# A change to a kernel

A Trainium2 kernel in raw Bass. Each change is traced through the code before it is run; then its result is given, and at the end why.

## The inputs

The reference program's inputs, by name, type and shape:

~~~text
x: float32 [8, 512, 256]
ctx_1024: float32 [8, 512, 256]
L0_attn_ln1_w: float32 [256]
L0_attn_ln1_b: float32 [256]
L0_attn_Wq: float32 [256, 256]
L0_attn_Wk: float32 [256, 256]
L0_attn_Wv: float32 [256, 256]
L0_attn_Wg: float32 [256, 256]
L0_attn_Wgk1: float32 [256, 16]
L0_attn_Wgk2: float32 [16, 256]
L0_attn_bgk2: float32 [256]
L0_attn_rms_w: float32 [64]
L0_attn_Wo: float32 [256, 256]
L0_attn_ln2_w: float32 [256]
L0_attn_ln2_b: float32 [256]
L0_attn_W1: float32 [256, 768]
L0_attn_b1: float32 [768]
L0_attn_W2: float32 [768, 256]
L0_attn_b2: float32 [256]
L0_xattn_wq_w: float32 [256, 256]
L0_xattn_wq_b: float32 [256]
L0_xattn_wk_w: float32 [256, 256]
L0_xattn_wk_b: float32 [256]
L0_xattn_wv_w: float32 [256, 256]
L0_xattn_wv_b: float32 [256]
L0_xattn_wo_w: float32 [256, 256]
L0_xattn_wo_b: float32 [256]
L0_ffn_gate_w: float32 [9, 256]
L0_ffn_dyn_gate_w: float32 [8, 128, 256]
L0_ffn_dyn_up_w: float32 [8, 128, 256]
L0_ffn_dyn_down_w: float32 [8, 256, 128]
L0_ffn_sh_gate_w: float32 [1, 512, 256]
L0_ffn_sh_up_w: float32 [1, 512, 256]
L0_ffn_sh_down_w: float32 [1, 256, 512]
L1_attn_norm_w: float32 [256]
L1_attn_in_proj_w: float32 [1288, 256]
L1_attn_conv_w: float32 [512, 4]
L1_attn_conv_b: float32 [512]
L1_attn_A_log: float32 [8]
L1_attn_D: float32 [8]
L1_attn_dt_bias: float32 [8]
L1_attn_out_proj_w: float32 [256, 512]
L1_xattn_T_field: float32 [32, 32, 16, 16]
L1_xattn_Wq_w: float32 [256, 256]
L1_xattn_Wq_b: float32 [256]
L1_xattn_Wo_w: float32 [256, 256]
L1_xattn_Wo_b: float32 [256]
L1_xattn_proj_w: float32 [24, 64]
L1_xattn_proj_b: float32 [24]
L1_xattn_geo_w: float32 [4]
L1_xattn_temperature: float32 []
L1_ffn_w_gate: int32 [768, 256]
L1_ffn_w_up: int32 [768, 256]
L1_ffn_w_down: int32 [256, 768]
~~~

## The kernel

This version passes the check below. Parts that the changes do not touch are left out, as marked.

~~~python
from contextlib import ExitStack
import concourse.bass as bass
from concourse import mybir
F32 = mybir.dt.float32
F32R = mybir.dt.float32r
I32 = mybir.dt.int32
U32 = mybir.dt.uint32
ALU = mybir.AluOpType
ACT = mybir.ActivationFunctionType
AX = mybir.AxisListType.X
PI = 3.141592653589793
TURN_HI = 6.28125
TURN_LO = 2 * PI - TURN_HI
ROUND = 12582912.0
P = 128
B, T, D = 8, 512, 256
NT = T // P
DC = D // P
# ... lines 19 to 21 left out
NE, TOPK, CAP, TOP_P, JITTER = 8, 4, 640, 0.75, 0.1
SHF = 4
MH, MN = 8, 128
MF = 4
SUB = 32
NSUB = P // SUB
HID = 768
HF = HID // P
# ... lines 30 to 32 left out
def f3(v, c):
    return v.rearrange("p (c n) -> p c n", c=c)
def flat(v):
    return v.rearrange("p a n -> p (a n)")
def over(v, n):
    return v.unsqueeze(2).to_broadcast([v.shape[0], v.shape[1], n])
def times(v, n):
    return v.unsqueeze(1).to_broadcast([v.shape[0], n, v.shape[1]])
# ... lines 41 to 62 left out
class Stage:
    def __init__(self, nc, ctx, label, psum, pool, rings=None):
        self.nc, self.ctx, self.label, self.psum = nc, ctx, label, psum
        self.pool, self.sems, self.place = pool, {}, {}
        self.rings = rings or {"short": psum[0:REGIONS], "long": psum[REGIONS:]}
# ... lines 68 to 71 left out
    def sb(self, name, shape, dt=F32):
        return self.ctx.enter_context(self.nc.sbuf_tensor(f"{self.label}_{name}", [P] + shape, dt))
    def sem(self, name):
        if name not in self.sems:
            self.sems[name] = self.pool.take(f"{self.label}_{name}", name.startswith(self.alone))
        return self.sems[name]
    def claim(self, name, ring="short"):
        n, i = divmod(self.turn[ring], len(self.rings[ring]))
        self.turn[ring] += 1
        self.place[name] = (ring, i, n)
        if n:
            self.nc.tensor.wait_ge(self.emptying(name), n)
        return self.region(name)
    def region(self, name):
        ring, i, _ = self.place[name]
        return self.rings[ring][i]
    def filling(self, name):
        return self.ring_sems.sem("psum_full_{}{}".format(*self.place[name]))
    def emptying(self, name):
        return self.ring_sems.sem("psum_free_{}{}".format(*self.place[name]))
    def full(self, name):
        return self.filling(name), self.place[name][2] + 1
    def emptied(self, name):
        return self.emptying(name), self.place[name][2] + 1
# ... lines 96 to 103 left out
def feature_major(st, name, w, col, rhs, tiles=2, m=P, kc=DC):
    o = st.claim(name)
    for i in range(tiles):
        for c in range(kc):
            last = st.nc.tensor.matmul(o[0:m, i, :], w[:, c, col + i * P:col + i * P + m], rhs[:, c, :],
                                       start=c == 0, stop=c == kc - 1)
    last.then_inc(st.filling(name), 1)
def token_major(st, name, lhs, w, kc=DC, base=0):
    o = flat(st.claim(name)[:])
    for t in range(NT):
        for c in range(kc):
            last = st.nc.tensor.matmul(o[:, t * D:t * D + D], lhs[:, base + c, t * P:t * P + P], w[:, base + c, :],
                                       start=c == 0, stop=c == kc - 1)
    last.then_inc(st.filling(name), 1)
class Norm:
    def __init__(self, st, s):
        self.st, self.s = st, s
# ... lines 121 to 129 left out
        nc, st, s = self.st.nc, self.st, self.s
# ... lines 131 to 147 left out
    def apply(self, dve, src, dst, rms=False):
        nc, st, s = self.st.nc, self.st, self.s
        dve.wait_ge(st.sem(f"rstd{s}"), self.asked)
        for t in range(NT):
            if rms:
                last = nc.vector.tensor_scalar(dst[:, t, :], src[:, t, :], self.rstd[:, t:t + 1], None, ALU.mult)
            else:
                last = nc.vector.tensor_scalar(dst[:, t, :], src[:, t, :], self.mv[:, t, 0:1],
                                               self.rstd[:, t:t + 1], ALU.subtract, ALU.mult)
        return last
    def gpsimd(self, pool, nth, neg_half, eps):
        nc, st, s = self.st.nc, self.st, self.s
# ... lines 160 to 173 left out
def copy_xT(st, act, name, xT, w=None, bias=None):
    act.wait_ge(*st.full(name))
    o = st.region(name)
    for c in range(DC):
        if w is None:
            last = st.nc.scalar.activation(xT[:, c, :], o[:, c, :], ACT.Copy)
        else:
            last = st.nc.scalar.activation(xT[:, c, :], o[:, c, :], ACT.Identity, scale=w[:, c:c + 1],
                                           bias=0.0 if bias is None else bias[:, c:c + 1])
    last.then_inc(st.emptying(name), 1)
def gla_layer(nc, A, K, psum, x_in, x_out, weights, SLOTS):
    weights, = weights
    with ExitStack() as ctx:
        st = Stage(nc, ctx, "gla", psum, K["sems"])
        ident, tri = K["ident"], K["tri"]
        wq, wk, wv, wg, wo, wgk1, wgk2, w1, w2 = (weights[n] for n in
                                                  ("Wq", "Wk", "Wv", "Wg", "Wo", "Wgk1", "Wgk2", "W1", "W2"))
        bufs = []
        for s in range(2):
            Z = {}
            for name in ("x", "xn", "res"):
                Z[name] = st.sb(f"{name}{s}", [NT, D])
# ... lines 196 to 199 left out
            Z["q"], Z["sg"], Z["v"] = f3(at(0, 1024), DC), f3(at(4, 1024), DC), f3(at(8, 1024), NT)
            Z["k"] = f3(at(12, 1024), DC)
            Z["L"], Z["z"], Z["E1"], Z["Eq"] = at(16, 1024), at(20, 1024), at(24, 1024), at(28, 1024)
            Z["kp"], o = [], 32 * 256
            for i in range(NSUB):
                n = SUB * (i + 1)
                Z["kp"].append(ar[:, o:o + 8 * n].rearrange("p (a n) -> p a n", a=8))
                o += 8 * n
            Z["lowT"] = Z["kp"][3][:, 0:4, :].rearrange("p a n -> p (a n)")
            Z["kdec"], Z["kdT"] = at(12, 1024), f3(at(20, 1024), DC)
            Z["osb"], Z["osq"], Z["og"] = at(0, 1024), at(12, 1024), f3(at(16, 1024), DC)
            Z["hid"], Z["hid2"] = f3(at(0, 3072), HF), f3(at(12, 3072), HF)
            Z["eT"], Z["eF"], Z["orms"] = st.sb(f"eT{s}", [8]), st.sb(f"eF{s}", [8]), st.sb(f"orms{s}", [16])
            Z["Hs"] = st.sb(f"Hs{s}", [NT - 1, DC, P])
            Z["ats"] = st.sb(f"ats{s}", [2, 2, DC, P])
            Z["qd"] = st.sb("qd0", [2 * DC * T])[:] if s == 0 else K["rooms"][1][:, 2048:2048 + 2 * DC * T]
            Z["qd"] = Z["qd"].rearrange("p (a h n) -> p a h n", h=2, n=SUB)
            bufs.append(Z)
        norms = {n: Norm(st, n) for n in ("first", "second", "last")}
        def order():
            yield "first", 0, 0
            yield "first", 0, 1
            yield "xT", 0, 0
# ... lines 223 to 262 stand in the diff
                yield "scores", c, 3
                yield "xT", c + 1, 0
                yield "o", c, 2
                yield "o", c, 3
                yield "last", b, 2
        work = [(what, b, i) for what, b, i in order() if 0 <= b < B]
        with nc.Block() as block:
            @block.tensor
            def _(pe):
                mm, tr = nc.tensor.matmul, nc.tensor.transpose
                pe.wait_ge(K["made"], 2)
                pe.wait_ge(st.sem("cleared"), REGIONS + 1)
                for what, b, i in work:
# ... lines 276 to 297 left out
                    elif what == "v":
                        token_major(st, f"v{b}", Z["xT"], wv)
                    elif what == "kdT":
                        pe.wait_ge(st.sem("kdec"), b + 1)
                        o = st.claim(f"kdT{b}")
                        for c in range(DC):
                            for t in range(NT):
                                last = tr(o[:, c, t * P:t * P + P], f3(Z["kdec"], 8)[:, c * NT + t, :], ident[:])
                        last.then_inc(st.filling(f"kdT{b}"), 1)
                    elif what == "dh":
# ... lines 308 to 310 left out
                        o = st.claim(f"dh{b}_{i}")
# ... lines 312 to 314 left out
                        last.then_inc(st.filling(f"dh{b}_{i}"), 1)
                    elif what == "scores":
# ... lines 317 to 319 left out
                        for j in range(NSUB):
                            n = SUB * (j + 1)
                            for c in range(DC):
                                last = mm(o[0:n, c, :, j * SUB:j * SUB + SUB], Z["kp"][j][:, c * NT + i, :],
                                          Z["qd"][:, (c * NT + i) * NSUB + j, :, :], start=True, stop=True)
                        last.then_inc(st.filling(f"at{b}_{i}"), 1)
                    elif what == "o":
                        if i == 0:
                            st.claim(f"o{b}", ring="long")
                        else:
                            pe.wait_ge(*st.emptied(f"dh{b}_{i - 1}"))
                        pe.wait_ge(*st.emptied(f"at{b}_{i}"))
                        oo, E1 = flat(st.region(f"o{b}")[:]), f3(Z["E1"], DC)
                        for c in range(DC):
                            if i:
                                mm(oo[:, i * D + c * P:i * D + c * P + P], E1[:, c, i * P:i * P + P],
                                   Z["Hs"][:, i - 1, c, :], start=True, stop=False)
                            for h in (2 * c, 2 * c + 1):
                                last = mm(oo[:, i * D + 64 * h:i * D + 64 * h + 64], Z["ats"][:, i % 2, h % 2, c, :],
                                          Z["v"][:, i, 64 * h:64 * h + 64], start=i == 0, stop=i == 0 or h == 2 * c + 1)
                        last.then_inc(st.sem("o_part") if i < NT - 1 else st.filling(f"o{b}"), 1)
                    elif what == "onT":
                        pe.wait_ge(st.sem("on"), b + 1)
                        transposes(st, pe, f"onT{b}", Z["xn"], ident[:])
                    elif what == "attn":
                        pe.wait_ge(*st.emptied(f"onT{b}"))
                        if b == 0:
                            weights.arrive(pe)
                        token_major(st, f"attn{b}", Z["og"], wo)
                    elif what == "xT2":
                        pe.wait_ge(st.sem("xn2"), b + 1)
                        transposes(st, pe, f"xT2_{b}", Z["xn"], ident[:])
                    elif what == "mlp":
# ... lines 353 to 360 stand in the diff
                    sp.dma_start(bufs[b % 2]["x"][:], tokens(x_in, b)).then_inc(st.sem(f"x_in{b % 2}"), 16)
                load(0)
                weights.load(sp, A)
                load(1)
                K["next_weights"][0].load(sp, A)
                K["later_consts"](sp)
                sp.wait_ge(*K["later_consts_in"])
                for what, b, i in work:
                    if what == "xT2" and b + 2 < B:
                        sp.wait_ge(st.sem("xn2"), b + 1)
                        sp.wait_ge(st.sem("res"), b + 1)
# ... lines 372 to 377 left out
            def _(act):
# ... lines 379 to 382 left out
                act.wait_ge(*K["first_consts_in"])
                for what, b, i in work:
# ... lines 385 to 391 left out
                    elif what == "q":
# ... lines 393 to 395 left out
                        A_(Z["q"], st.region(f"q{b}")[:], ACT.Copy, scale=64 ** -0.5).then_inc(st.emptying(f"q{b}"), 1)
# ... lines 397 to 399 left out
                    elif what == "z":
                        act.wait_ge(*st.full(f"z{b}"))
                        o, z = st.region(f"z{b}"), f3(Z["z"], DC)
# ... lines 403 to 405 left out
                    elif what == "g":
                        act.wait_ge(*st.full(f"g{b}"))
                        A_(Z["sg"], st.region(f"g{b}")[:], ACT.Silu).then_inc(st.emptying(f"g{b}"), 1)
                    elif what == "soft":
                        act.wait_ge(st.sem("z_abs"), b + 1)
                        A_(Z["z"], Z["z"], ACT.Exp, scale=-1.0).then_inc(st.sem("act_step"), 1)
                        act.wait_ge(st.sem("act_step"), nth())
                        A_(Z["z"], Z["z"], ACT.Ln, bias=1.0).then_inc(st.sem("softplus"), 1)
                    elif what == "v":
                        act.wait_ge(*st.full(f"v{b}"))
                        A_(Z["v"], flat(st.region(f"v{b}")[:]).rearrange("p (t n) -> p t n", t=NT), ACT.Copy).then_inc(
# ... lines 417 to 427 stand in the diff
                        A_(Z["osq"], o, ACT.Square).then_inc(st.sem("o_sq"), 1)
                        A_(Z["osb"], o, ACT.Copy).then_inc(st.emptying(f"o{b}"), 1)
                    elif what == "xT2":
                        copy_xT(st, act, f"xT2_{b}", Z["xT"], ln2w, ln2b)
                    elif what == "mlp":
                        act.wait_ge(*st.full(f"mlp{b}_{i}"))
                        o, hid = st.region(f"mlp{b}_{i}"), Z["hid"]
                        A_(hid[:, 2 * i, :], o[:, 0, :], ACT.Identity, bias=b1[:, 2 * i:2 * i + 1])
                        A_(hid[:, 2 * i + 1, :], o[:, 1, :], ACT.Identity, bias=b1[:, 2 * i + 1:2 * i + 2]).then_inc(
                            st.emptying(f"mlp{b}_{i}"), 1)
                    elif what == "leaky":
                        act.wait_ge(st.sem("leaky"), HF // 2 * b + i + 1)
                        h = Z["hid2"][:, 2 * i:2 * i + 2, :]
                        A_(h, h, ACT.Square).then_inc(st.sem("hid"), 1)
            @block.vector
            def _(dve):
                V = nc.vector
                TT, TS, STT = V.tensor_tensor, V.tensor_scalar, V.scalar_tensor_tensor
                nth = counter()
                bgk2, rmsw, resetting = K["bgk2"], K["rms_w"], K["chunk_mask"]
                def step(ins):
                    ins.then_inc(st.sem("dve_step"), 1)
                    dve.wait_ge(st.sem("dve_step"), nth())
                for region in psum:
                    V.memset(region[:], 0.0).then_inc(st.sem("cleared"), 1)
                for what, b, i in work:
                    Z = bufs[b % 2]
                    if what == "first" and i == 0:
# ... lines 456 to 466 stand in the diff
                        if b >= 2:
# ... lines 468 to 508 stand in the diff
                        for h in range(2):
                            rows = slice(64 * h, 64 * h + 64)
                            TT(Z["qd"][rows, :, h, :], Eq[rows, :, :], q[rows, :, :], ALU.mult)
                        TT(Z["E1"], Z["E1"], flat(Z["q"]), ALU.mult).then_inc(st.sem("qdec"), 1)
                    elif what == "kdT":
                        dve.wait_ge(*st.full(f"kdT{b}"))
                        V.tensor_copy(Z["kdT"], st.region(f"kdT{b}")[:]).then_inc(st.emptying(f"kdT{b}"), 1)
                    elif what == "dh":
                        dve.wait_ge(*st.full(f"dh{b}_{i}"))
                        o, Hs, eT = st.region(f"dh{b}_{i}"), Z["Hs"], Z["eT"]
                        for c in range(DC):
# ... lines 520 to 526 left out
                        last.then_inc(st.emptying(f"dh{b}_{i}"), 1)
                        dve.wait_ge(*st.emptied(f"dh{b}_{i}"))
                    elif what == "scores":
# ... lines 530 to 533 left out
                        causal = tri[:].bitcast(U32).unsqueeze(1).unsqueeze(1).to_broadcast([P, 2, DC, P])
# ... lines 535 to 537 left out
                    elif what == "square":
                        dve.wait_ge(st.sem("o_sq"), b + 1)
                        V.tensor_reduce(Z["orms"][:], f3(Z["osq"], 16), AX, ALU.add).then_inc(st.sem("o_ms"), 1)
                    elif what == "normed":
                        dve.wait_ge(st.sem("o_rms"), b + 1)
                        dve.wait_ge(*st.emptied(f"o{b}"))
                        TT(f3(flat(Z["xn"][:]), 16), f3(Z["osb"], 16), over(Z["orms"][:], 64), ALU.mult).then_inc(
# ... lines 545 to 550 left out
                    elif what == "attn":
                        dve.wait_ge(*st.full(f"attn{b}"))
                        dve.wait_ge(st.sem("biased"), b + 1)
                        TT(flat(Z["x"][:]), flat(Z["x"][:]), flat(st.region(f"attn{b}")[:]), ALU.add).then_inc(
# ... lines 555 to 561 left out
                    elif what == "leaky":
                        dve.wait_ge(*st.emptied(f"mlp{b}_{i}"))
                        h = Z["hid"][:, 2 * i:2 * i + 2, :]
                        STT(Z["hid2"][:, 2 * i:2 * i + 2, :], h, 0.01, h, ALU.mult, ALU.max).then_inc(
                            st.sem("leaky"), 1)
                    elif what == "last" and i == 0:
                        dve.wait_ge(*st.full(f"out{b}"))
                        dve.wait_ge(st.sem("res"), b + 1)
                        TT(flat(Z["res"][:]), flat(Z["res"][:]), flat(st.region(f"out{b}")[:]), ALU.add).then_inc(
# ... lines 571 to 575 left out
                        norms["last"].apply(dve, Z["res"], Z["res"]).then_inc(st.sem("x_out"), 1)
            @block.gpsimd
            def _(pool):
                G = nc.gpsimd
                nth, made = counter(), counter()
                def make(ins):
                    ins.then_inc(K["made"], 1)
                    pool.wait_ge(K["made"], made())
# ... lines 584 to 594 left out
                for what, b, i in work:
                    Z = bufs[b % 2]
                    if what == "first" and i == 0:
                        norms["first"].gpsimd(pool, nth, K["neg_half"], 1e-5)
# ... lines 599 to 610 left out
def xattn_layer(nc, A, K, psum, x_in, x_out, weights, SLOTS):
    weights, = weights
    with ExitStack() as ctx:
        st = Stage(nc, ctx, "xattn", psum, K["sems"], {"short": psum[0:REGIONS], "pv": [psum[REGIONS][:, 0, :]],
                                                       "rows": [psum[REGIONS][:, 1, :]]})
# ... lines 616 to 620 left out
        xs = [st.sb(f"x{i}", [NT, D]) for i in range(XS)]
# ... lines 622 to 628 left out
        o_T, attn, attnT = st.sb("o_T", [2, T]), st.sb("attn", [NT, D]), st.sb("attnT", [DC, T])
        recip = st.sb("recip", [NT, 4])
        q_bias, out_bias, v_bias = st.sb("q_bias", [DC]), st.sb("out_bias", [D]), o_T[:, :, 0:P]
        row = st.sb("row", [T], F32R)
        norm = Norm(st, 0)
        def ring(n):
            return n % RING
        def stacked(n):
            return st.sem(f"stack{ring(n)}"), 192 * (n // RING + 1)
# ... lines 638 to 648 left out
        with nc.Block() as block:
            @block.tensor
            def _(pe):
                mm, tr = nc.tensor.matmul, nc.tensor.transpose
                def by_keys(v):
# ... lines 654 to 657 left out
                    for r in range(2):
                        rows = slice(64 * r, 64 * r + 49)
                        last = mm(o[:, r, :], ks[rows, ring(n), a, j * P:j * P + P], qs[rows, ring(n), a, :],
                                  start=True, stop=True)
                    last.then_inc(st.filling(f"k{v}"), 1)
                def by_queries(u):
# ... lines 664 to 667 left out
                    for r in range(2):
                        rows = slice(64 * r, 64 * r + 48)
                        last = mm(o[:, r, :], qs[rows, ring(n), a, t * P:t * P + P], ks[rows, ring(n), a, :],
                                  start=True, stop=True)
                    last.then_inc(st.filling(f"q{u}"), 1)
                def values(p):
                    n, j = divmod(p, NT)
                    b, qd = divmod(n, XQ)
                    if j == 0:
                        st.claim(f"pv{n}", ring="pv")
# ... lines 678 to 689 left out
                def top_rows(n):
                    pe.wait_ge(*st.emptied(f"q{STEPS * n + STEPS - 1}"))
                    o = st.claim(f"top{n}", ring="rows")
# ... lines 693 to 695 left out
                def out_tokens(n):
                    pe.wait_ge(*st.emptied(f"pv{n}"))
                    o = st.claim(f"o{n}", ring="rows")
# ... lines 699 to 702 left out
                for u in steps:
# ... lines 704 to 719 left out
                    if (b := starts(u, KEYS)) is not None:
                        pe.wait_ge(st.sem(f"ctx_in{b % 2}"), 16 * (b // 2 + 1))
                        feature_major(st, f"kp{b}", wk, 0, ctxTs[b % 2])
# ... lines 723 to 727 left out
                    if (b := starts(u, VALUES)) is not None:
                        token_major(st, f"v{b}", ctxTs[b % 2], wv)
                        if b == 0:
                            pe.wait_ge(st.sem("v_bias"), 1)
                            o = st.claim("bias_rows", ring="rows")
                            for c in range(DC):
                                last = mm(o[:, 0:D], v_bias[:, c, :], wo[:, c, :], start=c == 0, stop=c == DC - 1)
# ... lines 735 to 738 left out
                    if (b := ends(u, OUT)) is not None:
                        pe.wait_ge(*st.emptied(f"attnT{b}"))
                        token_major(st, f"out{b}", attnT, wo)
            @block.sync
            def _(sp):
# ... lines 744 to 751 left out
                def stack(n):
# ... lines 753 to 755 left out
                    if qd == 0:
                        sp.wait_ge(*st.emptied(f"kp{b}"))
# ... lines 758 to 779 left out
                for r in range(2):
                    at = 48 + 64 * r
                    sp.dma_start(ks[at:at + 1, :, :, :].rearrange("p i a n -> p (i a) n").bitcast(F32),
                                 row[0:1, :].bitcast(F32).unsqueeze(1).to_broadcast([1, 2 * RING, T])).then_inc(
# ... lines 784 to 800 left out
            def _(act):
                A_ = nc.scalar.activation
                def exps(v):
# ... lines 804 to 811 left out
                    A_(probs[:, p % 3, a, :, :], st.region(f"k{v}")[:], ACT.Exp).then_inc(st.emptying(f"k{v}"), 1)
# ... lines 813 to 821 left out
                for u in steps:
# ... lines 823 to 825 left out
                    if u % STEPS == 1 and STEPS < u <= LAST + 1:
# ... lines 827 to 830 left out
                        A_(mxT[0:4, n % 2, :], st.region(f"top{n}")[0:4, :], ACT.Copy, scale=-1.0).then_inc(
# ... lines 832 to 862 left out
            def _(dve):
# ... lines 864 to 908 left out
                for u in steps:
# ... lines 910 to 918 left out
                    if starts(u, VALUES) == 0:
                        dve.wait_ge(*st.full("bias_rows"))
                        V.tensor_tensor(out_bias[:], st.region("bias_rows")[:, 0:D], K["xwo_b"], ALU.add).then_inc(
                            st.emptying("bias_rows"), 1)
                    if (b := ends(u, OUT)) is not None:
                        x = xs[b % XS]
                        dve.wait_ge(*st.full(f"out{b}"))
                        dve.wait_ge(st.sem("biased"), b + 1)
                        o = st.region(f"out{b}")
                        V.tensor_tensor(flat(x[:]), flat(x[:]), flat(o[:]), ALU.add).then_inc(st.emptying(f"out{b}"), 1)
# ... lines 929 to 934 left out
            def _(pool):
                nth = counter()
                for u in steps:
                    if (b := starts(u, XT)) is not None:
# ... lines 939 to 941 left out
                        nc.gpsimd.tensor_tensor(x[:], x[:], times(out_bias[:], NT), ALU.add).then_inc(
                            st.sem("biased"), 1)
# ... lines 944 to 946 left out
def moe_layer(nc, A, K, psum, x_in, x_out, weights, SLOTS):
    with ExitStack() as both, ExitStack() as ctx:
        weights, next_weights = weights
        banks = [psum[REGIONS][:, i, :] for i in range(2)]
        st = Stage(nc, ctx, "moe", psum, K["sems"], {"short": psum[0:REGIONS], "bank": banks})
        st.alone = ("added", "finished", "gathered")
# ... lines 953 to 956 left out
        sums = nc.dram_tensor("moe_sums", (B * T + CAP, D), F32, kind="Internal").ap()
# ... lines 958 to 981 left out
        after = mamba_program(nc, both, A, K, psum, xs, x_out, next_weights, st)
# ... lines 983 to 1039 left out
        with nc.Block() as block:
            @block.tensor
            def _(pe):
                mm, tr = nc.tensor.matmul, nc.tensor.transpose
                for what, b, i in work:
# ... lines 1045 to 1144 left out
                    elif what == "down":
# ... lines 1146 to 1153 left out
                        mm(o[:, 0:D], he[b % 2][:, T:CAP], wd[:, b, :], start=True, stop=True).then_inc(
# ... lines 1155 to 1170 left out
            def _(act):
                A_ = nc.scalar.activation
                for what, b, i in work:
# ... lines 1174 to 1192 left out
                    elif what == "exp":
                        act.wait_ge(st.sem("expo"), b + 1)
                        v = r[:, 14:18, :, 0:NE].rearrange("p k t e -> p (k t) e") if b == 0 else r[:, 21, :, :]
                        A_(v, v, ACT.Exp).then_inc(st.sem("exped"), 1)
# ... lines 1197 to 1208 left out
                    elif what == "turn_rows":
# ... lines 1210 to 1214 left out
                        A_(xeT[b % 2][:, :, T:CAP], f3(st.region(f"xe_end{b}")[:, 0:2 * P], DC), ACT.Copy).then_inc(
# ... lines 1216 to 1224 left out
            def _(dve):
# ... lines 1226 to 1228 left out
                def step(ins):
                    ins.then_inc(st.sem("dve_step"), 1)
                    dve.wait_ge(st.sem("dve_step"), nth())
# ... lines 1232 to 1235 left out
                scores, left, alive, size, work1, work2 = (tile(i) for i in range(6))
                PICK, KEEP, EXPO, RW, TAKEN, OUT, OPEN = 6, 10, 14, 18, 20, 21, 22
                def routing():
# ... lines 1239 to 1337 left out
                    TT(weight_low, o[:, :, 1, :], table[:, :, 1, :].bitcast(F32), ALU.subtract).then_inc(
# ... lines 1339 to 1470 left out
def mamba_program(nc, ctx, A, K, psum, xs, x_out, weights, before):
    st = Stage(nc, ctx, "mamba", psum, K["sems"])
# ... lines 1473 to 1486 left out
    sums = nc.dram_tensor("mamba_cs", (B, MH * T), F32, kind="Internal").ap()
    first, last_norm = Norm(st, "first"), Norm(st, "last")
# ... lines 1489 to 1539 left out
    mm, tr = nc.tensor.matmul, nc.tensor.transpose
    def tensor(pe, what, b, i):
        Z = of(b)
# ... lines 1543 to 1624 left out
    def sync(sp, what, b, i):
        if what == "csT":
            sp.wait_ge(*st.emptied(f"csT{b}"))
            sp.dma_start(sums[b:b + 1, :].rearrange("a (h n) -> (a h) n", h=MH), csT[0:MH, :]).then_inc(
                st.sem("sums_out"), 16)
            sp.wait_ge(st.sem("sums_out"), 16 * (b + 1))
        elif what == "fetch":
            for hp in (2 * i, 2 * i + 1):
                if b:
                    sp.wait_ge(*st.full(f"y{b - 1}_{i}"))
                sp.dma_start(inter[:, 2 * hp:2 * hp + 2, :].rearrange("p h n -> p (h n)"),
                             sums[b:b + 1, 2 * hp * T:(2 * hp + 2) * T].broadcast_to([P, 2 * T])).then_inc(
# ... lines 1637 to 1643 left out
    A_, act_nth = nc.scalar.activation, counter()
    def scalar(act, what, b, i):
        Z, x = of(b), xs[:, b, :, :]
        if what == "normed":
            if b == 0:
                A_(a_neg[:], K["A_log"], ACT.Exp).then_inc(st.sem("a_exp"), 1)
# ... lines 1650 to 1659 left out
        elif what == "soft":
            act.wait_ge(st.sem("dt_in"), b + 1)
            A_(Z["dts"][:, 1, :], Z["dts"][:, 1, :], ACT.Exp).then_inc(st.sem("act_step"), 1)
# ... lines 1663 to 1683 left out
        elif what == "b":
# ... lines 1685 to 1687 left out
            A_(flat(Z["bt"]), st.region(f"b{b}")[:], ACT.Copy).then_inc(st.emptying(f"b{b}"), 1)
# ... lines 1689 to 1697 left out
        elif what == "csT":
# ... lines 1699 to 1703 left out
            A_(Z["cs"][:, 1:3, :], Z["cs"][:, 1:3, :], ACT.Exp).then_inc(st.sem("dj_out"), 1)
        elif what == "spread":
            two = slice(2 * i, 2 * i + 2)
            act.wait_ge(st.sem("differences"), MF * b + i + 1)
            A_(intra[:, two, :], intra[:, two, :], ACT.Exp).then_inc(st.sem("decay"), 1)
            A_(inter[:, two, P:T], inter[:, two, P:T], ACT.Exp).then_inc(st.sem("decayed"), 1)
# ... lines 1710 to 1715 left out
    V = nc.vector
    TT, TS, STT = V.tensor_tensor, V.tensor_scalar, V.scalar_tensor_tensor
    dve_nth = counter()
    def vector(dve, what, b, i):
        def step(ins):
            ins.then_inc(st.sem("dve_step"), 1)
            dve.wait_ge(st.sem("dve_step"), dve_nth())
        Z, x = of(b), xs[:, b, :, :]
# ... lines 1724 to 1735 left out
        elif what == "steps":
# ... lines 1737 to 1741 left out
            TT(f3(dtA, NT), f3(dt, NT), times(a_neg[:], NT), ALU.mult).then_inc(st.sem("dtA"), 1)
# ... lines 1743 to 1751 left out
        elif what == "cs":
# ... lines 1753 to 1755 left out
            V.tensor_copy(flat(Z["cs"][:, 0:2, :]), o[:, 0:2 * NT * MH]).then_inc(st.emptying(f"cs{b}"), 1)
# ... lines 1757 to 1759 left out
        elif what == "cb":
# ... lines 1761 to 1763 left out
            TT(Z["cbm"], f3(st.region(f"cb{b}"), NT), times(tri[:], NT), ALU.mult).then_inc(
# ... lines 1765 to 1807 left out
        elif what == "masked":
# ... lines 1809 to 1811 left out
            TT(intra[:, two, :], intra[:, two, :], times(flat(Z["cbm"]), 2), ALU.mult).then_inc(
                st.sem("intra"), 1)
            dve.wait_ge(st.sem("decayed"), MF * b + i + 1)
# ... lines 1815 to 1830 left out
        elif what == "out":
            dve.wait_ge(*st.full(f"out{b}"))
            STT(flat(x), flat(x), 2.0, flat(st.region(f"out{b}")[:]), ALU.mult, ALU.add).then_inc(
# ... lines 1834 to 1855 left out
    after = Program(work, tensor, sync, scalar, vector, gpsimd)
    after.stored = (st.sem("stored"), 16 * B)
    return after
def psi_layer(nc, A, K, psum, x_in, x_out, weights, SLOTS):
    weights, = weights
    with ExitStack() as ctx:
        st = Stage(nc, ctx, "psi", psum, K["sems"], {"short": psum[0:REGIONS], "pv": [psum[REGIONS][:, i, :]
                                                                                      for i in range(2)]})
# ... lines 1864 to 1869 left out
        scale, recipT = st.sb("scale", [DC, T]), st.sb("recipT", [P])
# ... lines 1871 to 1885 left out
        scores = K["rooms"][0][:, 1024:1024 + GQ * T].rearrange("p (i n) -> p i n", i=GQ)
        low, sums, recip = st.sb("low", [2, GQ]), st.sb("sums", [2, GQ]), st.sb("recip", [GQ])
# ... lines 1888 to 1960 left out
        with nc.Block() as block:
            @block.tensor
            def _(pe):
                mm, tr = nc.tensor.matmul, nc.tensor.transpose
                for what, b, i in work:
# ... lines 1966 to 2035 left out
                    elif what == "sums":
                        pe.wait_ge(st.sem("recip"), b + 1)
                        tr(st.claim(f"sums{b}")[0:GQ, 0, 0:P], recip[:], ident[:]).then_inc(st.filling(f"sums{b}"), 1)
                    elif what == "spread":
                        pe.wait_ge(*st.emptied(f"sums{b}"))
# ... lines 2041 to 2095 left out
            def _(act):
                A_ = nc.scalar.activation
                for what, b, i in work:
# ... lines 2099 to 2114 left out
                    elif what == "growth":
                        act.wait_ge(st.sem("theta"), b + 1)
                        A_(growth[:], gen[:, :, 16:24], ACT.Exp).then_inc(st.sem("exp_theta"), 1)
# ... lines 2118 to 2133 left out
                    elif what == "score" and i < GQ:
# ... lines 2135 to 2140 left out
                        A_(wedge[:, i % 2, :], wedge[:, i % 2, :], ACT.Sqrt, scale=g_sq[:], bias=g_eps[:]).then_inc(
# ... lines 2142 to 2154 left out
                    elif what == "sums":
                        act.wait_ge(*st.full(f"sums{b}"))
                        if b:
                            act.wait_ge(*st.full(f"spread{b - 1}"))
                        A_(recipT[0:GQ, :], st.region(f"sums{b}")[0:GQ, 0, 0:P], ACT.Copy).then_inc(
                            st.emptying(f"sums{b}"), 1)
                    elif what == "spread":
# ... lines 2162 to 2165 left out
                        A_(scale[:], st.region(f"spread{b}")[:], ACT.Copy).then_inc(st.emptying(f"spread{b}"), 1)
            @block.vector
            def _(dve):
# ... lines 2169 to 2178 left out
                def step(ins):
                    ins.then_inc(st.sem("dve_step"), 1)
                    dve.wait_ge(st.sem("dve_step"), nth())
# ... lines 2182 to 2188 left out
                def products(i, c1, c2):
                    for gs, second in ((qg, z[:, c2, qg, 1:9]), (kg, zk[:, c2, :, 1:9])):
                        first = z[:, c1, gs, 0:8].unsqueeze(2).to_broadcast([P, GQ, 4, 8])
# ... lines 2192 to 2195 left out
                def features_of(b, i):
# ... lines 2197 to 2219 left out
                    elif i == 4:
                        TT(feat[:, :, 36:64], flat_pairs(0), flat_pairs(1), ALU.subtract).then_inc(st.sem("paired"), 1)
# ... lines 2222 to 2232 left out
                def split_of(b, i):
# ... lines 2234 to 2241 left out
                    else:
# ... lines 2243 to 2247 left out
                        TT(tS[:, kg, 17:34], narrow[:, kg, :], high[:, kg, :].bitcast(F32), ALU.subtract).then_inc(
# ... lines 2249 to 2288 left out
                for what, b, i in work:
# ... lines 2290 to 2324 left out
                    elif what == "recip":
                        dve.wait_ge(st.sem("exped"), GH * (b + 1))
                        if b:
                            dve.wait_ge(*st.full(f"sums{b - 1}"))
                        V.reciprocal(recip[:], sums[:, b % 2, :]).then_inc(st.sem("recip"), 1)
                    elif what == "scaled":
# ... lines 2331 to 2333 left out
                        TT(featT[:, i, :], st.region(f"pv{b}_{i}"), scale[:, i, :], ALU.mult).then_inc(
                            st.emptying(f"pv{b}_{i}"), 1)
                    elif what == "residual":
                        x = xs[b % XS]
                        dve.wait_ge(*st.full(f"out{b}"))
                        dve.wait_ge(st.sem("biased"), b + 1)
                        TT(flat(x[:]), flat(x[:]), flat(st.region(f"out{b}")[:]), ALU.add).then_inc(
# ... lines 2341 to 2348 left out
            def _(pool):
                G = nc.gpsimd
                nth = counter()
                def step(ins):
                    ins.then_inc(st.sem("pool_step"), 1)
                    pool.wait_ge(st.sem("pool_step"), nth())
                for what, b, i in work:
                    if what == "xT":
                        x = xs[b % XS]
                        pool.wait_ge(*st.full(f"xT{b}"))
                        G.tensor_tensor(x[:], x[:], times(K["pWo_b"], NT), ALU.add).then_inc(st.sem("biased"), 1)
# ... lines 2360 to 2372 left out
def ffn_layer(nc, A, K, psum, x_in, x_out, weights, SLOTS):
    weights, = weights
    with ExitStack() as ctx:
        st = Stage(nc, ctx, "ffn", psum, K["sems"])
# ... lines 2377 to 2400 left out
        with nc.Block() as block:
# ... lines 2402 to 2440 left out
            def _(act):
# ... lines 2442 to 2446 left out
                A_(w_down[:], w_down[:], ACT.Copy, scale=1.0 / 127.0).then_inc(st.sem("w_down"), 1)
                for what, b, e in work:
                    if what == "xT":
                        act.wait_ge(*st.full(f"xT{b}"))
                        if b >= 2:
                            act.wait_ge(*st.full(f"gu{b - 2}_{HF - 1}"))
                        A_(xhi[:, b % 2, :, :], st.region(f"xT{b}")[:], ACT.Copy).then_inc(st.sem("xhi"), 1)
                    elif what == "hidden":
                        n = HF * b + e
                        act.wait_ge(*st.full(f"gu{b}_{e}"))
                        if n >= 2:
                            act.wait_ge(*st.emptied("gu{}_{}".format(*divmod(n - 2, HF))))
# ... lines 2459 to 2466 left out
            def _(dve):
                V = nc.vector
                nth = counter()
                def low(b):
                    dve.wait_ge(st.sem("xhi"), b + 1)
                    V.tensor_tensor(xlo[:, b % 2, :, :], st.region(f"xT{b}")[:], xhi[:, b % 2, :, :].bitcast(F32),
                                    ALU.subtract).then_inc(st.emptying(f"xT{b}"), 1)
                weights.arrive(dve)
                for n in ("w_gate", "w_up"):
# ... lines 2476 to 2478 left out
                    V.scalar_tensor_tensor(wlo[n][:], weights[n].bitcast(I32), 1.0 / 127.0, whi[n][:].bitcast(F32),
                                           ALU.mult, ALU.subtract).then_inc(st.sem(f"split_{n}"), 1)
                    if n == "w_gate":
                        low(0)
                for what, b, e in work:
                    if what == "xT" and b:
                        low(b)
                    elif what == "hidden":
                        dve.wait_ge(st.sem("silu"), HF * b + e + 1)
# ... lines 2488 to 2491 left out
                    elif what == "down":
# ... lines 2493 to 2495 left out
                        V.tensor_tensor(one, one, flat(st.region(f"down{b}")[:]), ALU.add).then_inc(
# ... lines 2497 to 2518 left out
class Weights:
    def __init__(self, nc, room, arrived, names, shapes, first=0):
        self.arrays, at = {}, 0
        self.sem_of = {name: arrived[0 if i < first else -1] for i, name in enumerate(names)}
# ... lines 2523 to 2541 left out
        for sem in dict.fromkeys(self.sem_of.values()):
# ... lines 2543 to 2554 left out
def build(nc, A, out, run=6):
    with ExitStack() as ctx:
        def sb(name, shape, dt=F32):
            return ctx.enter_context(nc.sbuf_tensor(name, [P] + shape, dt))
# ... lines 2559 to 2563 left out
        made = ctx.enter_context(nc.semaphore("consts_made"))
        early_in = ctx.enter_context(nc.semaphore("first_consts_in"))
# ... lines 2566 to 2568 left out
        K = {"ident": sb("ident", [P]), "tri": sb("tri", [P]), "ones": sb("ones", [P]),
             "chunk_mask": sb("chunk_mask", [T]), "neg_half": sb("neg_half", [16]), "eps6": sb("eps6", [1])}
# ... lines 2571 to 2574 left out
        at, first, loads = 0, [], []
# ... lines 2576 to 2653 left out
~~~

## The check

Each version is built for the chip and then run in the instruction-level simulator with its race detector on. The run must end, and the outputs must be finite and agree with the reference within bounds. A version can fail by a data race, a semaphore race, a deadlock, NaN or inf, wrong values, a read of memory that it has not written, or a refusal by the build. The simulator fills memory that was never written with NaN and refuses most reads of bytes that still belong to an earlier tile.

## Change 1, to the kernel above

~~~diff
--- before.py
+++ after.py
@@ -223,40 +223,46 @@
             for b in range(-1, B):
                 c = b + 1
                 yield "square", b, 0
-                yield "biased", c, 0
                 yield "normed", b, 0
                 yield "low", c, 0
                 yield "q", c, 0
+                yield "z", c, 0
                 yield "onT", b, 0
+                yield "soft", c, 0
+                yield "g", c, 0
+                yield "sums", c, 0
                 yield "attn", b, 0
+                yield "v", c, 0
                 yield "second", b, 0
-                yield "z", c, 0
-                yield "soft", c, 0
+                yield "sums", c, 1
+                yield "k", c, 0
                 yield "second", b, 1
-                yield "g", c, 0
                 yield "xT2", b, 0
-                yield "k", c, 0
+                yield "sums", c, 2
+                yield "first", c + 1, 0
+                yield "biased", c, 0
+                yield "first", c + 1, 1
+                yield "exps", c, 0
                 yield "mlp", b, 0
-                yield "sums", c, 0
+                yield "exps", c, 1
+                yield "mlp", b, 1
                 yield "leaky", b, 0
-                yield "first", c + 1, 0
-                yield "first", c + 1, 1
-                yield "mlp", b, 1
+                yield "decayed", c, 0
+                yield "mlp", b, 2
                 yield "leaky", b, 1
-                yield "mlp", b, 2
                 yield "leaky", b, 2
-                yield "exps", c, 0
-                yield "decayed", c, 0
-                yield "v", c, 0
+                yield "decayed", c, 1
                 yield "out", b, 0
                 yield "kdT", c, 0
-                yield "last", b, 0
+                yield "out", b, 1
                 yield "scores", c, 0
                 yield "dh", c, 0
-                yield "last", b, 1
                 yield "dh", c, 1
                 yield "dh", c, 2
                 yield "o", c, 0
+                yield "out", b, 2
+                yield "last", b, 0
+                yield "last", b, 1
                 yield "scores", c, 1
                 yield "scores", c, 2
                 yield "o", c, 1
@@ -353,8 +359,14 @@
                         pe.wait_ge(*st.emptied(f"xT2_{b}"))
                         feature_major(st, f"mlp{b}_{i}", w1, 2 * i * P, Z["xT"])
                     elif what == "out":
-                        pe.wait_ge(st.sem("hid"), HF // 2 * (b + 1))
-                        token_major(st, f"out{b}", Z["hid2"], w2, kc=HF)
+                        pe.wait_ge(st.sem("hid"), HF // 2 * b + i + 1)
+                        o = flat((st.region(f"out{b}") if i else st.claim(f"out{b}"))[:])
+                        for t in range(NT):
+                            for c in (2 * i, 2 * i + 1):
+                                last = mm(o[:, t * D:t * D + D], Z["hid2"][:, c, t * P:t * P + P], w2[:, c, :],
+                                          start=c == 0 and t % 2 == 0, stop=c == HF - 1 and t % 2 == 1)
+                        if i == HF // 2 - 1:
+                            last.then_inc(st.filling(f"out{b}"), 1)
             @block.sync
             def _(sp):
                 def load(b):
@@ -417,11 +429,13 @@
                             st.emptying(f"v{b}"), 1)
                     elif what == "exps":
                         act.wait_ge(st.sem("logs"), b + 1)
-                        for kp in reversed(Z["kp"]):
-                            A_(kp, kp, ACT.Exp, scale=1.0 / 16)
-                        A_(Z["eF"][:], Z["eF"][:], ACT.Exp, scale=1.0 / 16)
-                        A_(Z["Eq"], Z["Eq"], ACT.Exp, scale=1.0 / 16)
-                        A_(Z["E1"], Z["L"], ACT.Exp, scale=1.0 / 16).then_inc(st.sem("exps"), 1)
+                        if i == 0:
+                            for kp in reversed(Z["kp"]):
+                                A_(kp, kp, ACT.Exp, scale=1.0 / 16)
+                            A_(Z["eF"][:], Z["eF"][:], ACT.Exp, scale=1.0 / 16).then_inc(st.sem("key_exps"), 1)
+                        else:
+                            A_(Z["Eq"], Z["Eq"], ACT.Exp, scale=1.0 / 16)
+                            A_(Z["E1"], Z["L"], ACT.Exp, scale=1.0 / 16).then_inc(st.sem("exps"), 1)
                     elif what == "square":
                         act.wait_ge(*st.full(f"o{b}"))
                         o = flat(st.region(f"o{b}")[:])
@@ -456,11 +470,10 @@
                         dve.wait_ge(st.sem(f"x_in{b % 2}"), 16 * (b // 2 + 1))
                         norms["first"].moments(dve, nth, Z["x"])
                     elif what == "first":
+                        if b >= 2:
+                            dve.wait_ge(*st.full(f"xT2_{b - 2}"))
                         norms["first"].apply(dve, Z["x"], Z["xn"]).then_inc(st.sem("xn1"), 1)
                     elif what == "biased":
-                        if b == 0:
-                            dve.wait_ge(*K["first_consts_in"])
-                            dve.wait_ge(K["made"], 9)
                         if b < 2:
                             for zeros in (Z["Hs"][:], Z["ats"][:], Z["qd"]):
                                 V.memset(zeros, 0.0)
@@ -468,41 +481,50 @@
                             dve.wait_ge(st.sem("stored"), 16 * (b - 1))
                         TT(Z["res"][:], Z["x"][:], times(K["b2"], NT), ALU.add).then_inc(st.sem("biased"), 1)
                     elif what == "z":
+                        if b == 0:
+                            dve.wait_ge(*K["first_consts_in"])
+                            dve.wait_ge(K["made"], 9)
                         dve.wait_ge(st.sem("z_abs"), b + 1)
                         o, E1 = st.region(f"z{b}"), f3(Z["E1"], DC)
                         for c in range(DC):
                             last = TS(E1[:, c, :], o[:, c, :], bgk2[:, c:c + 1], 0.0, ALU.add, ALU.min)
                         last.then_inc(st.emptying(f"z{b}"), 1)
                     elif what == "sums":
-                        L = f3(Z["L"], DC)
-                        dve.wait_ge(st.sem("softplus"), b + 1)
-                        dve.wait_ge(*st.emptied(f"z{b}"))
-                        step(TT(Z["z"], Z["E1"], Z["z"], ALU.subtract))
-                        for c in range(DC):
-                            last = V.tensor_tensor_scan(L[:, c, :], resetting[:], f3(Z["z"], DC)[:, c, :], 0.0,
-                                                        ALU.mult, ALU.add)
-                        step(last)
+                        L, mid = f3(Z["L"], DC), SUB // 2 - 1
                         Lt, Lb = f3(Z["L"], 8), f3(Z["L"], 8 * NSUB)
-                        mid = SUB // 2 - 1
-                        TT(f3(Z["Eq"], 8 * NSUB), Lb, Lb[:, :, mid:mid + 1].to_broadcast([P, 8 * NSUB, SUB]),
-                           ALU.subtract)
-                        TT(Z["eF"][:], Lt[:, :, P - 1], Lt[:, :, P - SUB + mid], ALU.subtract)
-                        for j in range(NSUB):
-                            n, to = SUB * (j + 1), j * SUB + mid
-                            last = TT(Z["kp"][j], Lt[:, :, to:to + 1].to_broadcast([P, 8, n]), Lt[:, :, 0:n],
-                                      ALU.subtract)
-                        last.then_inc(st.sem("logs"), 1)
+                        if i == 0:
+                            dve.wait_ge(st.sem("softplus"), b + 1)
+                            dve.wait_ge(*st.emptied(f"z{b}"))
+                            step(TT(Z["z"], Z["E1"], Z["z"], ALU.subtract))
+                            for c in range(DC):
+                                last = V.tensor_tensor_scan(L[:, c, :], resetting[:], f3(Z["z"], DC)[:, c, :], 0.0,
+                                                            ALU.mult, ALU.add)
+                            last.then_inc(st.sem("scanned"), 1)
+                        elif i == 1:
+                            dve.wait_ge(st.sem("scanned"), b + 1)
+                            TT(f3(Z["Eq"], 8 * NSUB), Lb, Lb[:, :, mid:mid + 1].to_broadcast([P, 8 * NSUB, SUB]),
+                               ALU.subtract)
+                            TT(Z["eF"][:], Lt[:, :, P - 1], Lt[:, :, P - SUB + mid], ALU.subtract)
+                        else:
+                            for j in range(NSUB):
+                                n, to = SUB * (j + 1), j * SUB + mid
+                                last = TT(Z["kp"][j], Lt[:, :, to:to + 1].to_broadcast([P, 8, n]), Lt[:, :, 0:n],
+                                          ALU.subtract)
+                            last.then_inc(st.sem("logs"), 1)
                     elif what == "decayed":
+                        if i == 0:
+                            dve.wait_ge(st.sem("key_exps"), b + 1)
+                            dve.wait_ge(*st.emptied(f"k{b}"))
+                            kt = f3(flat(Z["k"]), 8)
+                            for j in reversed(range(NSUB)):
+                                last = TT(Z["kp"][j], kt[:, :, 0:SUB * (j + 1)], Z["kp"][j], ALU.mult)
+                            step(last)
+                            TT(f3(Z["kdec"], 8), Z["kp"][NSUB - 1], over(Z["eF"][:], P), ALU.mult).then_inc(
+                                st.sem("kdec"), 1)
+                            continue
                         dve.wait_ge(st.sem("exps"), b + 1)
-                        dve.wait_ge(*st.emptied(f"k{b}"))
-                        kt = f3(flat(Z["k"]), 8)
-                        step(TT(Z["kp"][NSUB - 1], kt, Z["kp"][NSUB - 1], ALU.mult))
-                        for j in range(NSUB - 1):
-                            TT(Z["kp"][j], kt[:, :, 0:SUB * (j + 1)], Z["kp"][j], ALU.mult)
+                        dve.wait_ge(*st.emptied(f"q{b}"))
                         step(V.tensor_copy(Z["eT"][:], f3(Z["E1"], 8)[:, :, P - 1]))
-                        TT(f3(Z["kdec"], 8), Z["kp"][NSUB - 1], over(Z["eF"][:], P), ALU.mult).then_inc(
-                            st.sem("kdec"), 1)
-                        dve.wait_ge(*st.emptied(f"q{b}"))
                         if b >= 2:
                             dve.wait_ge(*st.full(f"at{b - 2}_{NT - 1}"))
                         Eq, q = f3(Z["Eq"], 8 * NSUB), f3(flat(Z["q"]), 8 * NSUB)
~~~

### Trace

1. The hunks in order.
- `order()`: `"z"`, `"soft"`, `"g"`, `"v"`, `"k"` and `"sums"` move earlier. `"biased"` moves after `"first", c + 1, 0`. `"sums"` gets three parts, `"exps"` and `"decayed"` two, `"out"` three. `"out", b, 2` comes after `"o", c, 0`.
- PE `"out"`: `token_major` becomes three partial passes over one claimed PSUM region, with `filling` incremented only at i = 2.
- ACT `"exps"`: new semaphore `key_exps`, covering `kp` and `eF`; `exps` stays for `Eq` and `E1`.
- DVE `"first"`: a new wait on `xT2_{b-2}`. The constants wait moves from `"biased"` to `"z"`.
- DVE `"sums"`: new semaphore `scanned`. DVE `"decayed"`: split in two, with a `continue`.

2. How many PSUM regions serve the "short" ring? `token_major` writes `o[:, t * D:t * D + D]` with NT = 4 and D = 256, so 1024 fp32 columns, which is 4 KiB per partition, or two 2 KiB banks. The Trainium skill's PSUM page gives 8 banks per partition, so at most 4 such regions exist. The stage splits them as `psum[0:REGIONS]` and `psum[REGIONS:]`. DVE increments `cleared` once per region of `psum`, and PE waits for `REGIONS + 1`. Other layers index `psum[REGIONS]`. So REGIONS is at most 3, and "long" has at least one region.

3. The new partial sums. With HF = 6, pass i takes c = 2i and 2i + 1. At i = 0, t = 0, c = 0 has start set and clears the bits of bank 0, then writes columns 0-255. For t = 1, c = 0 there is no start; columns 256-511 have clear bits, so it overwrites. t = 2 starts bank 1 and t = 3 overwrites there. Passes 1 and 2 set no start and add. This agrees with the PSUM page's idiom of `first_mm` only on the first matmul in a bank with disjoint columns. The arithmetic is sound provided nobody else uses the region meanwhile.

4. Are the operands present at each pass? PE waits `hid >= 3*b + i + 1`, and ACT increments `hid` once per `"leaky"`, after squaring chunks 2i and 2i + 1. For b = 0, i = 0 the wait is 1, for i = 2 it is 3. The chunks read are exactly those squared.

5. Who else claims while `out{b}` is open? PE runs `work` in order. For b = 0, c = 1 the list is `out 0,0`; `kdT 1`; `out 0,1`; `scores 1,0`; `dh 1,0`; `dh 1,1`; `dh 1,2`; `o 1,0`; `out 0,2`. The region is claimed at `out 0,0`; filling comes only at `out 0,2`.

6. Run the claims. Let `out0` take turn k of the short ring. `kdT1` takes k + 1 through `o = st.claim(f"kdT{b}")`. `scores` fills `at1_0`; its claim line is left out, but its ring can be bounded. The stage was made without `rings`, so only "short" and "long" exist. On "long", `at{b}_1` would be claimed while `o{b}`, claimed at `"o"` i = 0, is unfilled until i = 3, which a one-region ring would not survive; with REGIONS = 3, then, `at1_0` is short turn k + 2. `dh1_0` is claimed by `o = st.claim(f"dh{b}_{i}")`, default "short", turn k + 3.

7. What does turn k + 3 wait for? `divmod(k + 3, 3)` gives the same index as `out0` and a round one higher, n + 1. `claim` issues `nc.tensor.wait_ge(self.emptying(name), n)` with that higher round. The semaphore is named by ring and index only, so it counts one increment per previous occupant, and the wait needs `out0` to have been emptied. With fewer regions in the ring the collision only comes sooner.

8. Can `out0` be emptied before that wait? Its reader is DVE at `"last"`, i = 0: `dve.wait_ge(*st.full(f"out{b}"))`, then the add into `res`. `full` needs `last.then_inc(st.filling(f"out{b}"), 1)`, guarded by `if i == HF // 2 - 1`, thus i = 2. That matmul stands after `dh 1,0` in PE's own instruction stream. PE is stopped in the claim's wait and never issues it. No other printed increment touches that region in this round.

9. Could an earlier trip mask it? On the first trip b = -1 the `"out"` items are dropped by `if 0 <= b < B`, so `kdT0`, `at0_0`, `dh0_0` pass. Trips b = 0 to 6 have the conflict; b = 7 has c = 8 and drops the claims. Before the change `out` was claimed, filled and signalled inside one `token_major`, so `dh` waited only for DVE. The stop is therefore at the second trip, independent of timing.

10. Remaining places: could something fail sooner? `scanned` is incremented by the last scan, and `sums` i = 1 waits `b + 1` before reading `L`; i = 2 follows on the same DVE queue behind that wait. `logs` still follows the `Eq`, `eF` and `kp` writes. `key_exps` follows the `kp` and `eF` activations on ACT's queue.

11. `decayed` i = 0 waits `key_exps` and `k` emptied; the `step` after the reversed products makes `kp[3]` complete before `kdec` reads it. `decayed` i = 1 waits `exps` and `q` emptied. The `continue` skips only the rest of that DVE item, as the second part is its own work entry.

12. `first c+1` writes `xn` of buffer (b + 2) % 2, which `xT2_b` transposes read; the added `full(f"xT2_{b - 2}")`, with its own b two higher, covers exactly that. The `biased` memsets of `Hs`, `ats`, `qd` still precede `decayed` 1, `dh` and `scores` on DVE. The `made` and constants wait sits at `z`, before `bgk2`, `resetting` and the later `K["b2"]` read on DVE. No earlier fault shows in the printed lines.

13. Weighing. The circular wait in steps 6 to 8 is certain: PE waits for `out0` to be emptied, DVE waits for it to be filled, and the filling lies behind PE's wait. It involves no timing window. The `at` claim is left out, and step 6 fixes its ring. The forecast is that the run stops on trip b = 0, at the claim of `dh1_0`, as a deadlock.

Verdict before the run: it deadlocks (chance of passing: 3 in 100).

### Result

The version deadlocked.

~~~text
DeadlockException: Deadlock detected!
simulate(): machine quiescent with 50 timeline(s) still parked — deadlock:
  core 0 I-1738: parked on SemWait { wait: SyncWait { sync_type: semaphore, id: 129, ant_name: Some("gla_x_out"), wait_mode: sem_ge_imm, wait_value: Some(1), wait_reg: None }, receive_overhead_ns: 0 }
  core 0 I-1861: parked on SemWait { wait: SyncWait { sync_type: semaphore, id: 114, ant_name: Some("gla_psum_full_short1"), wait_mode: sem_ge_imm, wait_value: Some(13), wait_reg: None }, receive_overhead_ns: 8 }
  core 0 I-2387: parked on SemWait { wait: SyncWait { sync_type: semaphore, id: 114, ant_name: Some("gla_psum_full_short1"), wait_mode: sem_ge_imm, wait_value: Some(11), wait_reg: None }, receive_overhead_ns: 7 }
[cut]
~~~

## Trying a fix

Steps 6 to 8 found it: `gla_psum_full_short1` at 11 is the fill of `dh1_0`, turn 31, behind `out0`, turn 28, in region 1. `"out", b, 2` must precede `"dh", c, 0`; so must `"last", b, 0`, since DVE would otherwise wait at `dh` before emptying `out0`.

~~~diff
--- before.py
+++ after.py
@@ -257,10 +257,10 @@
                 yield "out", b, 1
                 yield "scores", c, 0
+                yield "out", b, 2
+                yield "last", b, 0
                 yield "dh", c, 0
                 yield "dh", c, 1
                 yield "dh", c, 2
                 yield "o", c, 0
-                yield "out", b, 2
-                yield "last", b, 0
                 yield "last", b, 1
                 yield "scores", c, 1
~~~

PE now finishes `out0` before claiming `dh1_0`, and DVE empties it before waiting for that tile. While `out0` is open only `kdT1` and `at1_0` are claimed, which fits three regions, and `at1_0` needs only the emptied `mlp0_2`. The three passes and split exponentials stay. The remaining risk is a fault in later trips, or in left-out handlers of the moved items, that the stop hid; the printed waits show none. Chance of passing: 85 in 100.

The patched version passed the check.

The run confirms that moving both items cures the deadlock and that it hid no second fault that the check finds; the patched version was not run on a chip. It gives up placing pass 2 and `"last", b, 0` behind `"o", c, 0`, but keeps the three passes. "must precede" holds for the printed rings, with `"out", b, 0` and the claims after it left in their places. Turns 28 and 31 rest on left-out claims.

## Why change 1 failed

The rule is the code's: `claim` stops PE until the region's previous holder is emptied, so neither a holder's fill nor its emptying may stand, in its own engine's order, behind the claim that wraps to it or behind a wait that can pass only after that claim. Before the change `token_major` filled `out` within one item, and `"last", b, 0` stood before `"dh", c, 0`.

A chip would hang too (not run): the Trainium skill's page on debugging hangs lists unsatisfiable semaphore waits as a cause.

The trace in hindsight. The forecast was right, by the real cause; steps 6 to 8 decide it. Step 13's "DVE waits for it to be filled" is false as the state at the stop: `"dh", c, 0` precedes `"last", b, 0` in the work list, so DVE stands at `dh1_0`. The trace thus missed a second tie: on the short ring, filling `out0` early would not have been enough. Step 6 rests on the left-out `at` claim; the printed 11 and 13 fit three short regions with `at` on the short ring, k = 28.

To carry over. When one PSUM fill is split into passes with other claims between them, count ring turns from its claim to its fill and to its emptying in every engine's order: a claim that wraps to that region before the fill stops the queue that should fill it, and one before the emptying never ends if the engine that empties first waits for work behind that claim.
